# A change to a kernel

A Trainium2 kernel in raw Bass. Each change is traced through the code before it is run; then its result is given, and at the end why.

## The inputs

From the reference program:

~~~python
kernel_name = 'mk_decoder_postln_d2_seqx_r8_d598a5'
~~~

The reference program's inputs, by name, type and shape:

~~~text
x: float32 [32, 128, 128]
ctx_1024: float32 [32, 128, 128]
L0_attn_Wq: float32 [128, 128]
L0_attn_bq: float32 [128]
L0_attn_Wk: float32 [128, 128]
L0_attn_bk: float32 [128]
L0_attn_Wv: float32 [128, 128]
L0_attn_bv: float32 [128]
L0_attn_Wo: float32 [128, 128]
L0_attn_bo: float32 [128]
L0_attn_dist_scale: float32 []
L0_attn_W1: float32 [128, 512]
L0_attn_b1: float32 [512]
L0_attn_W2: float32 [512, 128]
L0_attn_b2: float32 [128]
L0_attn_ln1_g: float32 [128]
L0_attn_ln1_b: float32 [128]
L0_attn_ln2_g: float32 [128]
L0_attn_ln2_b: float32 [128]
L0_xattn_Wq: float32 [128, 128]
L0_xattn_bq: float32 [128]
L0_xattn_Wk: float32 [128, 128]
L0_xattn_bk: float32 [128]
L0_xattn_Wv: float32 [128, 128]
L0_xattn_bv: float32 [128]
L0_xattn_Wo: float32 [128, 128]
L0_xattn_bo: float32 [128]
L0_ffn_Wg: float32 [8, 128]
L0_ffn_W1: float32 [8, 256, 128]
L0_ffn_b1: float32 [8, 256]
L0_ffn_W2: float32 [8, 256, 128]
L0_ffn_b2: float32 [8, 256]
L0_ffn_W3: float32 [8, 128, 256]
L0_ffn_b3: float32 [8, 128]
L1_attn_w_qkv: float32 [128, 384]
L1_attn_w_proj: float32 [128, 128]
L1_attn_b_proj: float32 [128]
L1_xattn_Wi: float32 [128, 128]
L1_xattn_bi: float32 [128]
L1_xattn_Wg: float32 [128, 128]
L1_xattn_bg: float32 [128]
L1_xattn_A: float32 [128, 128]
L1_xattn_Bm: float32 [128, 128]
L1_xattn_Wo: float32 [128, 128]
L1_xattn_bo: float32 [128]
L1_xattn_decay: float32 [1, 16, 1]
L1_ffn_switch_w: float32 [128, 8]
L1_ffn_switch_b: float32 [8]
L1_ffn_w1: float32 [8, 128, 512]
L1_ffn_b1: float32 [8, 512]
L1_ffn_w2: float32 [8, 512, 128]
L1_ffn_b2: float32 [8, 128]
~~~

## The kernel

This version passes the check below. Parts that the changes do not touch are left out, as marked.

~~~python
from contextlib import ExitStack
import numpy as np
import concourse.bass as bass
from concourse import mybir
F32 = mybir.dt.float32
BF16 = mybir.dt.bfloat16
I32 = mybir.dt.int32
U32 = mybir.dt.uint32
ACT = mybir.ActivationFunctionType
ALU = mybir.AluOpType
AX = mybir.AxisListType
P = 128
BATCH = 32
SLOTS = 4
TURNS = BATCH // SLOTS
HEADS = 16
DH = P // HEADS
G = 4
VC = 32
SCALE = float(np.float32(1.0) / np.sqrt(np.float32(DH)))
EPS = 1e-5
MASKED = -1e30
WINDOW = 64
EXPERTS = 8
# ... lines 25 to 30 left out
class Chain:
    def __init__(self, eng, sem, turn, per_turn):
        self.eng, self.sem, self.turn, self.per_turn, self.count = eng, sem, turn, per_turn, 0
    def mark(self, ins):
        ins.then_inc(self.sem, 1)
        self.count += 1
        return self.sem, self.turn * self.per_turn + self.count
    def wait(self, step):
        self.eng.wait_ge(*step)
    def close(self):
        assert self.count == self.per_turn, f"per_turn should be {self.count}"
LEAD = 8
def give_leads(eng, ctx):
    for sem in ctx.led:
        eng.sem_inc(sem, LEAD)
class Phase(ExitStack):
# ... lines 47 to 50 left out
    def sem(self, name, lead=0):
        self.sems.append(self.nc.alloc_semaphore(name))
        if lead:
            self.led.append(self.sems[-1])
        return self.sems[-1]
# ... lines 56 to 58 left out
def stand_alone(eng, c):
    eng.sem_inc(c["stood"], 1)
def bcast(ap, n):
    return ap.unsqueeze(2).to_broadcast([ap.shape[0], ap.shape[1], n])
def repeat(ap, n):
    return ap.unsqueeze(1).to_broadcast([ap.shape[0], n, ap.shape[1]])
def tile_of(big, n):
    return big[:, bass.ds(n, 1), :].rearrange("p o a -> p (o a)")
def dram_tile(d, n):
    return d[bass.ds(n, 1)].rearrange("o p a -> (o p) a")
# ... lines 69 to 73 left out
ROWS = tuple((n, P) for n in ("a_bv", "a_bo", "a_b2", "ln1_g", "ln1_b", "ln2_g", "ln2_b", "x_bv", "x_bo", "l_bo")) + (
    ("iota8", EXPERTS), ("row_base", EXPERTS), ("gate1_b", EXPERTS), ("iota_tiles", TILES0), ("ds_col", 1))
PARTS = 4
def load_constants(nc, ctx, d):
    c = dict()
    loads = []
    def sb(name, shape, dt=F32):
        return ctx.enter_context(nc.sbuf_tensor("c_" + name, shape, dt))
# ... lines 82 to 88 left out
    for k in range(PARTS):
        part = slice(k * n // PARTS, (k + 1) * n // PARTS)
        loads.append((matrices[:, part], d["matrices"][:, part]))
    rows, n = packed("rows", ROWS)
    loads.append((rows[:], d["rows"].partition_broadcast(P)))
    c["a_w2"] = c["a_w2"].rearrange("p (k n) -> p k n", n=P)
    c["bias0"] = sb("bias0", [P, HEADS, P])
    loads.append((c["bias0"][:], d["head_mask"].partition_broadcast(P)))
    c["nds"] = sb("nds", [P, 1])
    c["zeros"] = sb("zeros", [P, P])
# ... lines 99 to 104 stand in the diff
    with Phase(nc) as inner:
        loaded = inner.sem("constants_loaded")
        nds_ready = inner.sem("nds_ready")
        made = inner.sem("constants_made")
        block = inner.enter_context(nc.Block())
        @block.sync
        def _(sp):
            for tile, src in loads[0::2]:
                sp.dma_start(tile, src).then_inc(loaded, 16)
        @block.scalar
        def _(act):
            for tile, src in loads[1::2]:
                act.dma_start(tile, src).then_inc(loaded, 16)
        @block.vector
        def _(dve):
            nc.vector.memset(c["zeros"][:], 0.0)
            nc.vector.memset(c["one_row"][:], 1.0)
            nc.vector.memset(c["ones"][:], 1.0)
# ... lines 123 to 128 stand in the diff
            dve.wait_ge(nds_ready, 1)
            nc.vector.scalar_tensor_tensor(out=c["bias0"][:], in0=repeat(c["dist"][:], HEADS), scalar=c["nds"][:],
                                           in1=c["bias0"][:], op0=ALU.mult, op1=ALU.add).then_inc(made, 1)
            dve.wait_ge(made, 1)
    return c
def attention_buffers(nc, ctx, tag, ps, rope=False):
    def sb(name, shape):
        return [ctx.enter_context(nc.sbuf_tensor(f"{tag}_{name}{s}", shape, F32)) for s in range(SLOTS)]
    def sem(name, lead=0):
        return ctx.sem(f"{tag}_{name}", lead)
    b = dict(ps=ps, **{name: sem(name) for name in (
        "k_done", "k_rotated", "qv_done", "k_ready", "v_ready", "scores_done", "scores_biased", "max_ready", "probs_ready",
        "probs_transposed", "probs_t_ready", "mixed", "mix_back", "rsum_ready",
        "mix_scaled", "mix_transposed", "mixT_ready", "attn_done")})
    b["mix_copied"] = [sem("mix_copied_even"), sem("mix_copied_odd")]
    b["qm"] = sb("q_by_place", [P, G, P])
    b["kg"] = sb("k_by_group", [P, G, P])
    b["va"] = sb("values", [P, HEADS, VC])
    if rope:
        b["turned"] = sb("q_k_turned", [P, 2, P])
    b["sc"] = sb("scores", [P, G, P])
    b["nmax"] = sb("neg_max", [P, G])
    b["pr"] = sb("probs", [P, G, P])
    b["pt"] = sb("probs_t", [P, G * P])
    b["ot"] = sb("mix_t", [P, G * P])
    b["rs"] = sb("rsum", [P, HEADS])
    b["mix"] = sb("mix", [P, P])
    b["mixT"] = sb("mixT", [P, P])
# ... lines 157 to 161 left out
        nc.tensor.matmul(b["ps"]["x"][s][:, 0:P], lhsT=w["wk"][:], rhs=src[s], start=True, stop=True)\
            .then_inc(b["k_done"], 1)
def pe_queries(nc, pe, b, w, q_src, kv_src, ready):
    for s in range(SLOTS):
# ... lines 166 to 172 left out
            nc.tensor.matmul(bank_y[:, 0:P], lhsT=w["wq"][:], rhs=q_src[s], start=True, stop=True)
            v = bank_y[:, P:2 * P]
        nc.tensor.matmul(v, lhsT=kv_src[s], rhs=w["wv"][:], start=True, stop=True).then_inc(b["qv_done"], 1)
def act_keys(nc, act, b, w, m):
    for s in range(SLOTS):
        act.wait_ge(b["k_rotated" if w["rope"] else "k_done"], m * SLOTS + (s + 1))
        src = b["turned"][s][:, 1, :] if w["rope"] else b["ps"]["x"][s][:, 0:P]
        for g in range(G):
            last = nc.scalar.activation(b["kg"][s][:, g, :], src, ACT.Identity, bias=w["bk_by_group"][:, g:g + 1],
                                        scale=w["mask_k"][:, g:g + 1])
        last.then_inc(b["k_ready"], 1)
def dve_queries(nc, dve, b, w, m, chain, slots=range(SLOTS)):
    for s in slots:
        dve.wait_ge(b["qv_done"], m * SLOTS + (s + 1))
        bank_x, bank_y = b["ps"]["x"][s], b["ps"]["y"][s]
        if w["rope"]:
            both = bank_y[:].rearrange("p (a u) -> p a u", u=P)
            nc.vector.tensor_tensor(b["pr"][s][:, 0:2, :], both[:, 0:2, :], repeat(w["cos"][:], 2), ALU.mult)
            step = chain.mark(nc.vector.tensor_tensor(b["pr"][s][:, 2:4, :], both[:, 2:4, :], repeat(w["sin"][:], 2), ALU.mult))
            chain.wait(step)
            nc.vector.tensor_tensor(b["turned"][s][:], b["pr"][s][:, 0:2, :], b["pr"][s][:, 2:4, :], ALU.add)\
                .then_inc(b["k_rotated"], 1)
            nc.vector.tensor_copy(b["va"][s][:, :, 0:DH], bank_x[:, 0:P].rearrange("p (h d) -> p h d", d=DH))
# ... lines 196 to 201 left out
            nc.vector.tensor_tensor(b["va"][s][:, :, 0:DH], bank_y[:, P:2 * P].rearrange("p (h d) -> p h d", d=DH),
                                    w["bv"][:].rearrange("p (h d) -> p h d", d=DH), ALU.add).then_inc(b["v_ready"], 1)
def pe_attention(nc, pe, b, w, m, first=None, first_mix=None, beside=None):
    bank_x, bank_y = b["ps"]["x"], b["ps"]["y"]
    def mix(j, s):
# ... lines 207 to 214 left out
    def scores(j, s):
# ... lines 216 to 222 left out
    def turn(j, s):
        pe.wait_ge(b["probs_ready"], m * UNITS + (SLOTS * j + s + 1))
        for g in range(G):
            last = nc.tensor.transpose(bank_x[s][:, g * P:(g + 1) * P], b["pr"][s][:, g, :], w["ident"][:])
        last.then_inc(b["probs_transposed"], 1)
# ... lines 228 to 241 left out
            last = nc.tensor.transpose(bank_x[s][:, j * P:(j + 1) * P], b["ot"][s][:, j * P:(j + 1) * P], w["ident"][:])
# ... lines 243 to 245 left out
        nc.tensor.transpose(bank_y[s][:, 0:P], b["mix"][s][:], w["ident"][:]).then_inc(b["mix_transposed"], 1)
    for s in range(SLOTS):
        pe.wait_ge(b["mixT_ready"], m * SLOTS + (s + 1))
        nc.tensor.matmul(bank_y[s][:, P:2 * P], lhsT=b["mixT"][s][:], rhs=w["wo"][:],
                         start=True, stop=True).then_inc(b["attn_done"], 1)
def act_attention(nc, act, b, m, beside=None):
    for k in range(UNITS + 1):
        if k < UNITS:
            s = k % SLOTS
            act.wait_ge(b["max_ready"], m * UNITS + (k + 1))
            for g in range(G):
                last = nc.scalar.activation(b["pr"][s][:, g, :], b["sc"][s][:, g, :], ACT.Exp,
                                            bias=b["nmax"][s][:, g:g + 1], scale=1.0)
# ... lines 259 to 273 left out
def dve_attention(nc, dve, b, w, m, chain, beside=None):
    for k in range(UNITS):
        j, s = k // SLOTS, k % SLOTS
        dve.wait_ge(b["scores_done"], m * UNITS + (k + 1))
        bias = w["bias"][:, G * j:G * j + G, :] if w["bias_by_head"] else repeat(w["bias"][:], G)
        nc.vector.tensor_tensor(b["sc"][s][:], b["ps"]["x"][s][:].rearrange("p (g u) -> p g u", g=G), bias,
                                ALU.add).then_inc(b["scores_biased"], 1)
        dve.wait_ge(b["scores_biased"], m * UNITS + (k + 1))
        nc.vector.tensor_reduce(b["nmax"][s][:], b["sc"][s][:], AX.X, ALU.max, negate=True)\
# ... lines 283 to 287 left out
        nc.vector.tensor_copy(b["ot"][s][:], b["ps"]["y"][s][:]).then_inc(b["mix_copied"][1], 1)
    for s in range(SLOTS):
        dve.wait_ge(b["mix_back"], m * SLOTS + (s + 1))
        mixed = b["ps"]["x"][s][:].rearrange("p (h c) -> p h c", c=VC)
        nc.vector.reciprocal(b["rs"][s][:], mixed[:, :, DH]).then_inc(b["rsum_ready"], 1)
        mixed = b["ps"]["x"][s][:].rearrange("p (j g c) -> p j g c", c=VC, j=G)
        dve.wait_ge(b["rsum_ready"], m * SLOTS + (s + 1))
        nc.vector.tensor_tensor(b["mix"][s][:].rearrange("p (g j d) -> p j g d", g=G, j=G), mixed[:, :, :, 0:DH],
                                b["rs"][s][:].rearrange("p (j g) -> p j g", g=G).unsqueeze(3).to_broadcast([P, G, G, DH]),
                                ALU.mult).then_inc(b["mix_scaled"], 1)
def norm_buffers(nc, ctx, tag, c):
    def sb(name, shape):
        return ctx.enter_context(nc.sbuf_tensor(f"{tag}_{name}", shape, F32))
    return dict(c=c, stats=[sb(f"stats{s}", [P, 6]) for s in range(SLOTS)], mv=sb("mean_var", [P, SLOTS, 2]),
                ve=sb("var_eps", [P, SLOTS]), rstd=sb("rstd", [P, SLOTS]),
                var_ready=ctx.sem(f"{tag}_var_ready"), rstd_ready=ctx.sem(f"{tag}_rstd_ready"))
def dve_norm_begin(nc, dve, n, chain, src, src_step, gain=None):
    steps = list(src_step)
    for s in range(SLOTS):
        chain.wait(steps[s])
        steps[s] = chain.mark(nc.vector.bn_stats(n["stats"][s][:], src[s]))
# ... lines 309 to 311 left out
        steps[s] = chain.mark(nc.vector.bn_aggr(n["mv"][:, s, :], n["stats"][s][:]))
    chain.wait(steps[-1])
    nc.vector.tensor_scalar_add(n["ve"][:], n["mv"][:, :, 1], EPS).then_inc(n["var_ready"], 1)
# ... lines 315 to 319 left out
def dve_norm_end(nc, dve, n, chain, index, src, steps, dst, offset=None, free=None, done=None):
    steps = list(steps)
    dve.wait_ge(n["rstd_ready"], index + 1)
    for s in range(SLOTS):
        if free:
            free(s)
        if offset:
            chain.wait(steps[s])
            ins = nc.vector.scalar_tensor_tensor(out=dst[s], in0=src[s], scalar=n["rstd"][:, s:s + 1], in1=offset[s],
                                                 op0=ALU.mult, op1=ALU.add)
        else:
            ins = nc.vector.tensor_scalar(dst[s], src[s], n["mv"][:, s, 0:1], n["rstd"][:, s:s + 1],
                                          ALU.subtract, ALU.mult)
# ... lines 333 to 338 left out
def dve_norm(nc, dve, n, chain, index, src, src_step, dst, affine=None, free=None, done=None):
    gain, offset = affine or (None, None)
    steps = dve_norm_begin(nc, dve, n, chain, src, src_step, gain)
    return dve_norm_end(nc, dve, n, chain, index, src, steps, dst, offset, free, done)
def pool_norm(nc, pool, n, c, index):
    pool.wait_ge(n["var_ready"], index + 1)
    nc.gpsimd.tensor_tensor(n["rstd"][:], n["ve"][:], c["minus_half"][:], ALU.pow).then_inc(n["rstd_ready"], 1)
def banks(nc, ctx, tag):
    def by_slot(name):
        return [ctx.enter_context(nc.psum_tensor(f"{tag}_bank_{name}{s}", [P, 512], F32)) for s in range(SLOTS)]
    return dict(x=by_slot("x"), y=by_slot("y"))
LOGITS, COUNTS = 2, 3
def route_buffers(nc, ctx, tag, picks):
    def sb(name, shape, dt=F32):
        return ctx.enter_context(nc.sbuf_tensor(f"{tag}_{name}", shape, dt))
    def sem(name, lead=0):
        return ctx.sem(f"{tag}_{name}", lead)
    return dict(picks=picks, logits=sb("logits", [P, SLOTS, EXPERTS]), top=sb("top", [P, SLOTS, 8]),
                at=sb("at", [P, SLOTS, 8], U32), at_f=sb("at_f", [P, SLOTS, 8]),
                hot=[sb(f"hot{q}", [P, SLOTS, EXPERTS]) for q in range(picks)],
                any=sb("any", [P, SLOTS, EXPERTS], BF16), place=sb("place", [P, SLOTS, EXPERTS]),
                put=[sb(f"put{q}", [P, SLOTS, EXPERTS]) for q in range(picks)],
                row_u=sb("row_u", [P, SLOTS, picks], U32), gap=sb("gap", [P, SLOTS, EXPERTS]),
# ... lines 362 to 367 left out
        last = nc.tensor.matmul(bank[LOGITS][:, s * EXPERTS:(s + 1) * EXPERTS], lhsT=xT[s], rhs=gate[:],
                                start=True, stop=True)
# ... lines 370 to 374 left out
        for before in range(s):
# ... lines 376 to 388 left out
        step = chain.mark(nc.vector.tensor_copy(r["logits"][:], logits))
    else:
        step = chain.mark(nc.vector.tensor_tensor(r["logits"][:], logits, repeat(gate_bias[:], SLOTS), ALU.add))
    chain.wait(step)
    stand_alone(dve, c)
    steps = [chain.mark(nc.vector.max(r["top"][:, s, :], r["logits"][:, s, :])) for s in range(SLOTS)]
# ... lines 395 to 397 left out
        step = chain.mark(nc.vector.max_index(r["at"][:, s, :], r["top"][:, s, :], r["logits"][:, s, :]))
# ... lines 399 to 403 left out
        step = chain.mark(nc.vector.tensor_tensor(r["hot"][q][:], repeat(c["iota8"][:], SLOTS),
                                                  r["at_f"][:, :, q:q + 1].to_broadcast(wide), ALU.is_equal))
# ... lines 406 to 453 left out
        def sb(name, shape, dt=F32):
            return [ctx.enter_context(nc.sbuf_tensor(f"e_{name}{s}", shape, dt)) for s in range(SLOTS)]
        def sem(name, lead=0):
            return ctx.sem("e_" + name, lead)
# ... lines 458 to 487 left out
            def load(i, s):
                sp.dma_start(xin[s][:], dram_tile(d["x"], i * SLOTS + s)).then_inc(x_loaded[s], 16)
                sp.dma_start(cin[s][:], dram_tile(d["ctx"], i * SLOTS + s)).then_inc(x_loaded[s], 16)
# ... lines 491 to 514 left out
            def front(i):
                for s in range(SLOTS):
                    pe.wait_ge(x_loaded[s], i * 32 + 32)
                    nc.tensor.transpose(ps["x"][s][:, 0:P], xin[s][:], c["ident"][:])
                    nc.tensor.transpose(ps["x"][s][:, P:2 * P], cin[s][:], c["ident"][:]).then_inc(x_transposed, 1)
                pe_keys(nc, pe, b, wa, xT, lambda s: pe.wait_ge(xT_ready, i * SLOTS + (s + 1)))
                pe_queries(nc, pe, b, wa, xT, xT, lambda s: pe.wait_ge(cross_joined, LEAD + i * SLOTS))
# ... lines 522 to 564 left out
            def front(i):
                for s in range(SLOTS):
                    act.wait_ge(x_transposed, i * SLOTS + (s + 1))
                    act.wait_ge(ctx_saved[s], LEAD + i * 16)
                    nc.scalar.activation(xc[s][:], ps["x"][s][:, 0:2 * P], ACT.Copy).then_inc(xT_ready, 1)
                act_keys(nc, act, b, wa, i * 2)
# ... lines 571 to 672 left out
        def sb(name, shape, dt=F32):
            return ctx.enter_context(nc.sbuf_tensor(f"{tag}_{name}", shape, dt))
        def sem(name, lead=0):
            return ctx.sem(f"{tag}_{name}", lead)
# ... lines 677 to 737 left out
    def sb(name, shape):
        return ctx.enter_context(nc.sbuf_tensor(name + tag, shape, F32))
# ... lines 740 to 747 left out
def phase_experts(nc, c, keep, kept, e, tag, gated, sorted_rows, out_rows, loaded):
    with Phase(nc) as ctx:
        def sb(name, shape, dt=F32):
            return [ctx.enter_context(nc.sbuf_tensor(f"{tag}_{name}{s}", shape, dt)) for s in range(SLOTS)]
        def sem(name, lead=0):
            return ctx.sem(f"{tag}_{name}", lead)
# ... lines 754 to 765 left out
        tiles = kept["tiles"]
# ... lines 767 to 773 left out
        def _(sp):
            give_leads(sp, ctx)
            def load(i, k):
                if not (isinstance(i, int) and i * SLOTS + k < SLOTS):
                    sp.wait_ge(rows_transposed, i * SLOTS + (k - SLOTS + 1))
                row = sp.value_load(kept["tile_row"][0:1, bass.ds(i * SLOTS + k, 1)], min_val=0,
                                    max_val=EXPERTS * REGION - P)
                sp.dma_start(rows[k % SLOTS][:], sorted_rows[bass.ds(row, P), :]).then_inc(rows_loaded[k % SLOTS], 16)
# ... lines 782 to 796 left out
        def _(pe):
            def turned(i, k):
# ... lines 799 to 848 left out
        def _(dve):
# ... lines 850 to 856 left out
            def gated_by(i, k):
                if gated:
                    dve.wait_ge(act_ready, i * SLOTS + (k + 1))
                    nc.vector.tensor_tensor(h[k % SLOTS][:, 0:FF0], h[k % SLOTS][:, 0:FF0], pre[k % SLOTS][:, FF0:2 * FF0],
                                            ALU.mult).then_inc(h_ready, 1)
# ... lines 862 to 903 left out
            def turn(i):
                for s in range(SLOTS):
                    act.wait_ge(pre_ready, i * SLOTS + (s + 1))
                    if gated:
                        nc.scalar.activation(h[s][:, 0:FF0], pre[s][:, 0:FF0], ACT.Silu).then_inc(act_ready, 1)
                    else:
                        nc.scalar.activation(h[s][:], pre[s][:], ACT.Gelu_apprx_tanh).then_inc(h_ready, 1)
# ... lines 911 to 913 left out
def gather_buffers(nc, ctx, tag, picks, sets=1):
    def sb(name, shape, dt=F32):
        return [ctx.enter_context(nc.sbuf_tensor(f"{tag}_{name}{h}", shape, dt)) for h in range(sets)]
    return dict(picks=picks, rows=sb("g_rows", [P, SLOTS, picks], U32), weights=sb("g_weights", [P, SLOTS, picks]),
                y=[[[ctx.enter_context(nc.sbuf_tensor(f"{tag}_g_y{h}_{q}_{s}", [P, P], F32)) for s in range(SLOTS)]
                    for q in range(picks)] for h in range(sets)],
                rows_ready=ctx.sem(f"{tag}_g_rows_ready"),
                gathered=[[ctx.sem(f"{tag}_g_gathered{h}_{s}") for s in range(SLOTS)] for h in range(sets)])
def pool_gather(nc, pool, g, c, kept, turn, src, h=0):
    nc.gpsimd.tensor_copy(g["weights"][h][:], kept["weights"][:, bass.ds(turn * SLOTS, SLOTS), :])
    nc.gpsimd.tensor_copy(g["rows"][h][:], kept["out_rows"][:, bass.ds(turn * SLOTS, SLOTS), :]).then_inc(g["rows_ready"], 1)
    pool.wait_ge(g["rows_ready"], turn + 1)
    stand_alone(pool, c)
    for s in range(SLOTS):
        for q in range(g["picks"]):
# ... lines 929 to 1110 stand in the diff
    with Phase(nc) as ctx:
        def sb(name, shape, dt=F32):
            return ctx.enter_context(nc.sbuf_tensor("n_" + name, shape, dt))
        def sem(name, lead=0):
            return ctx.sem("n_" + name, lead)
        gates, drive = sb("gates", [P, P, BATCH]), sb("drive", [P, P, BATCH])
        wi, wg, wa, wb = (sb(n, [P, P]) for n in ("wi", "wg", "wa", "wb"))
        bi, bg, decay = (sb(n, [P, 1]) for n in ("bi", "bg", "decay"))
        squares = sb("squares", [P, BATCH, P])
        mem, kept, inp, gate, part, blend = ([sb(f"{n}{k}", [P, CHUNK * P]) for k in range(2)]
                                                 for n in ("mem", "kept", "inp", "gate", "part", "blend"))
        gated = [sb(f"gated{k}", [P, BATCH]) for k in range(2)]
        pi, pg, pc = ([ctx.enter_context(nc.psum_tensor(f"n_{n}{k}", [P, 512], F32)) for k in range(2)]
# ... lines 1124 to 1138 left out
        def _(sp):
# ... lines 1140 to 1144 left out
            for k in range(CHUNKS):
                sp.dma_start(squares[:, k * CHUNK:(k + 1) * CHUNK, :],
                             scr["ctxT"][k * CHUNK:(k + 1) * CHUNK].rearrange("b p t -> p b t")).then_inc(ctx_loaded[k], 16)
        @block.vector
        def _(dve):
            nc.vector.memset(gated[0][:], 0.0).then_inc(gated_ready, 1)
            dve.wait_ge(w_loaded, 16 * 7)
            def memory(k):
# ... lines 1153 to 1161 left out
                nc.vector.tensor_tensor(kept[k % 2][:], mem[k % 2][:],
                                        xT_all[:, k * CHUNK:(k + 1) * CHUNK, :].rearrange("p b t -> p (b t)"),
                                        ALU.mult).then_inc(kept_ready, 1)
            def blended(k):
# ... lines 1166 to 1168 left out
                nc.vector.tensor_tensor(part[k % 2][:], gate[k % 2][:], inp[k % 2][:], ALU.mult).then_inc(part_ready, 1)
# ... lines 1170 to 1280 left out
        def sb(name, shape, dt=F32):
            return ctx.enter_context(nc.sbuf_tensor(f"p_{name}", shape, dt))
        def sem(name, lead=0):
            return ctx.sem("p_" + name, lead)
# ... lines 1285 to 1351 left out
            def turn(i):
                act.wait_ge(x6_transposed, i + 1)
                nc.scalar.activation(x6T[:].rearrange("p s t -> p (s t)"), x6_bank[:], ACT.Copy).then_inc(x6T_ready, 1)
                act_route(nc, act, r, i)
# ... lines 1356 to 1408 left out
        def sb(name, shape, dt=F32):
            return [ctx.enter_context(nc.sbuf_tensor(f"f_{name}{s}", shape, dt)) for s in range(SLOTS)]
        def sem(name, lead=0):
            return ctx.sem("f_" + name, lead)
# ... lines 1413 to 1422 left out
            def load(i, h):
                for s in range(SLOTS):
                    sp.dma_start(x6[h][s][:], dram_tile(scr["x6"], i * SLOTS + s)).then_inc(x6_loaded[h][s], 16)
# ... lines 1426 to 1444 left out
            def gather(i, h):
                pool_gather(nc, pool, g, c, keep["route1"], i, scr["expert_out1"], h)
# ... lines 1447 to 1532 left out
    def sb(name, shape, dt=F32):
        return ctx.enter_context(nc.sbuf_tensor("keep_" + name, shape, dt))
# ... lines 1535 to 1568 left out
def kernel(**inputs):
# ... lines 1570 to 1573 left out
    dram = {name: nc.dram_tensor("in_" + name, a.shape, mybir.dt.from_np(a.dtype), kind="ExternalInput").ap()
# ... lines 1575 to 1579 left out
~~~

## The check

Each version is built for the chip and then run in the instruction-level simulator with its race detector on. The run must end, and the outputs must be finite and agree with the reference within bounds. A version can fail by a data race, a semaphore race, a deadlock, NaN or inf, wrong values, a read of memory that it has not written, or a refusal by the build. The simulator fills memory that was never written with NaN and refuses most reads of bytes that still belong to an earlier tile.

## Change 1, to the kernel above

~~~diff
--- before.py
+++ after.py
@@ -99,6 +99,9 @@
     c["one_row"] = sb("one_row", [P, EXPERTS])
     c["tri"] = sb("tri", [P, P], BF16)
     c["ones"] = sb("ones", [P, P], BF16)
+    c["ident_bf"] = sb("ident_bf", [P, P], BF16)
+    c["causal_bf"] = sb("causal_bf", [P, P], BF16)
+    c["rope"] = sb("rope", [P, G, P])
     c["minus_half"] = sb("minus_half", [P, SLOTS])
     c["a_bk_by_group"], c["x_bk_by_group"] = sb("a_bk_by_group", [P, G]), sb("x_bk_by_group", [P, G])
     c["stood"] = nc.alloc_semaphore("stood")
@@ -123,6 +126,10 @@
             nc.vector.memset(c["minus_half"][:], -0.5)
             dve.wait_ge(loaded, 16 * len(loads))
             nc.vector.tensor_copy(c["tri"][:], c["tri_f"][:])
+            nc.vector.tensor_copy(c["ident_bf"][:], c["ident"][:])
+            nc.vector.tensor_copy(c["causal_bf"][:], c["causal"][:])
+            nc.vector.tensor_copy(c["rope"][:, 0:2, :], repeat(c["cos"][:], 2))
+            nc.vector.tensor_copy(c["rope"][:, 2:4, :], repeat(c["sin"][:], 2))
             nc.vector.tensor_scalar(c["a_bk_by_group"][:], c["mask_k"][:], c["a_bk"][:], None, ALU.mult)
             nc.vector.tensor_scalar(c["x_bk_by_group"][:], c["mask_k"][:], c["x_bk"][:], None, ALU.mult)
             nc.vector.tensor_scalar_mul(c["nds"][:], c["ds_col"][:], -SCALE).then_inc(nds_ready, 1)
@@ -929,182 +936,267 @@
             nc.gpsimd.indirect_dma_start(out=g["y"][h][q][s][:], out_offset=None, in_=src,
                                          in_offset=bass.IndirectOffsetOnAxis(ap=g["rows"][h][:, s, q:q + 1], axis=0))\
                 .then_inc(g["gathered"][h][s], 16)
-LINKS3 = 24
+def due(tick, offset):
+    n, rest = divmod(tick - offset, G)
+    return n if rest == 0 and 0 <= n < BATCH else None
+def ring(nc, ctx, name, shape, n, dt=F32):
+    return [ctx.enter_context(nc.sbuf_tensor(f"{name}_{k}", shape, dt)) for k in range(n)]
+UNITS_ALL = BATCH * G
 def phase_decode(nc, c, d, keep, scr, xT_all, experts1):
     with Phase(nc) as ctx:
-        def sb(name, shape, dt=F32):
-            return [ctx.enter_context(nc.sbuf_tensor(f"d_{name}{s}", shape, dt)) for s in range(SLOTS)]
-        def sem(name, lead=0):
-            return ctx.sem("d_" + name, lead)
-        ps = banks(nc, ctx, "d")
-        b = attention_buffers(nc, ctx, "d", ps, rope=True)
-        nrm = norm_buffers(nc, ctx, "d", c)
-        g = gather_buffers(nc, ctx, "d", 2)
-        w = dict(wq=c["l_wq"], wqp=c["l_wqp"], wk=c["l_wk"], wkp=c["l_wkp"], wv=c["l_wv"], wo=c["l_wo"], bias=c["causal"], bk_by_group=c["zeros"],
-                  bias_by_head=False, rope=True, ident=c["ident"], mask_q=c["mask_q"], mask_k=c["mask_k"],
-                  cos=c["cos"], sin=c["sin"])
-        x3, sub4, x4, x4T, x4_bo = sb("x3", [P, P]), sb("sub4", [P, P]), sb("x4", [P, P]), sb("x4T", [P, P]), sb("x4_bo", [P, P])
-        sub5, x5 = sb("sub5", [P, P]), sb("x5", [P, P])
-        x3_loaded = [sem(f"x3_loaded{s}") for s in range(SLOTS)]
-        joined, x4_ready, x4_transposed, x4T_ready = sem("joined"), sem("x4_ready"), sem("x4_transposed"), sem("x4T_ready")
-        x4_bo_ready, attn_joined = sem("x4_bo_ready"), sem("attn_joined", LEAD)
-        x5_ready, x5_transposed, x5T_ready = sem("x5_ready"), sem("x5_transposed"), sem("x5T_ready")
-        dve_step, first_step, buffers_set = sem("dve_step"), sem("first_step"), sem("buffers_set")
+        def sem(name):
+            return ctx.sem("d_" + name)
+        def tiles(name, shape, n=2):
+            return ring(nc, ctx, "d_" + name, shape, n)
+        def bank(name):
+            return ctx.enter_context(nc.psum_tensor(f"d_bank_{name}", [P, 512], F32))
+        route = keep["route0"]
+        quad = ctx.enter_context(nc.psum_tensor("d_bank_scores", [P, G, 512], F32))
+        turned_bank, mix_bank, vec_bank, act_bank = bank("turned"), bank("mix"), bank("vec"), bank("act")
+        y = [tiles("first", [P, P], 4), tiles("second", [P, P], 4)]
+        x3, sub4, x4, x4T, x4_bo = (tiles("x3", [P, P], 4), tiles("sub4", [P, P]), tiles("x4", [P, P]), tiles("x4T", [P, P]),
+                                    tiles("x4_bo", [P, P], 5))
+        halves, qk, k_place, va = (tiles("halves", [P, G, P]), tiles("q_k_rotated", [P, 2, P]), tiles("k_by_place", [P, G, P]),
+                                   tiles("values", [P, HEADS, VC], 3))
+        nmax, sc, pr, pt = tiles("neg_max", [P, G]), tiles("scores", [P, G, P]), tiles("probs", [P, G, P]), tiles("probs_t", [P, G * P])
+        ot, rs, mix, mixT = tiles("mix_t", [P, G * P]), tiles("rsum", [P, HEADS]), tiles("mix", [P, P]), tiles("mixT", [P, P])
+        sub5, x5 = tiles("sub5", [P, P]), tiles("x5", [P, P])
+        stats, mv = tiles("stats", [P, 6], 4), tiles("mean_var", [P, 2], 8)
+        ve, rstd = tiles("var_eps", [P, 1], 8), tiles("rstd", [P, 1], 8)
+        x3_loaded, gathered = [sem(f"x3_loaded{k}") for k in range(4)], [sem(f"gathered{k}") for k in range(4)]
+        joined4, x4_ready, x4_transposed, x4T_ready, x4_bo_ready = (
+            sem("joined4"), sem("x4_ready"), sem("x4_transposed"), sem("x4T_ready"), sem("x4_bo_ready"))
+        qk_done, v_done, halves_ready, v_ready, rotated, k_ready = (
+            sem("qk_done"), sem("v_done"), sem("halves_ready"), sem("v_ready"), sem("rotated"), sem("k_ready"))
+        scores_done, max_ready, shifted, probs_ready, probs_turned, probs_t_ready, mixed = (
+            sem("scores_done"), sem("max_ready"), sem("shifted"), sem("probs_ready"), sem("probs_turned"), sem("probs_t_ready"),
+            sem("mixed"))
+        mix_copied, mix_back, rsum_ready, mix_scaled, mix_turned, mixT_ready, attn_done = (
+            sem("mix_copied"), sem("mix_back"), sem("rsum_ready"), sem("mix_scaled"), sem("mix_turned"), sem("mixT_ready"),
+            sem("attn_done"))
+        joined5, x5_ready, x5_turned, x5T_ready = sem("joined5"), sem("x5_ready"), sem("x5_turned"), sem("x5T_ready")
+        var4_ready, rstd4_ready, var5_ready, rstd5_ready = (sem("var4_ready"), sem("rstd4_ready"), sem("var5_ready"),
+                                                            sem("rstd5_ready"))
+        links, buffers_set = sem("links"), sem("buffers_set")
         block = ctx.enter_context(nc.Block())
+        FIRST, LAST = -17, UNITS_ALL + 12
+        TICKS = range(FIRST, LAST)
         @block.sync
         def _(sp):
-            give_leads(sp, ctx)
-            def load(i):
-                for s in range(SLOTS):
-                    sp.dma_start(x3[s][:], dram_tile(scr["x3"], i * SLOTS + s)).then_inc(x3_loaded[s], 16)
-            load(0)
-            sp.wait_ge(joined, SLOTS)
+            def load(b):
+                if b >= 4:
+                    sp.wait_ge(joined4, b - 3)
+                sp.dma_start(x3[b % 4][:], dram_tile(scr["x3"], b)).then_inc(x3_loaded[b % 4], 16)
+            for b in range(4):
+                load(b)
+            sp.wait_ge(joined4, 1)
             load_experts(sp, keep, experts1, d, ("s_w1", "s_w2", "s_b1", "s_b2"))
-            with sp.Fori(0, TURNS - 1) as i:
-                sp.wait_ge(joined, i * SLOTS + SLOTS)
-                load(i + 1)
+            for b in range(4, BATCH):
+                load(b)
         @block.gpsimd
         def _(pool):
-            def gather(i):
-                pool_gather(nc, pool, g, c, keep["route0"], i, scr["expert_out0"])
-            def with_bias(i):
-                for s in range(SLOTS):
-                    pool.wait_ge(x4_ready, i * SLOTS + (s + 1))
-                    pool.wait_ge(attn_joined, LEAD + i * SLOTS)
-                    nc.gpsimd.tensor_tensor(x4_bo[s][:], x4[s][:], c["l_bo"][:], ALU.add).then_inc(x4_bo_ready, 1)
-            gather(0)
-            pool_norm(nc, pool, nrm, c, 0)
-            with_bias(0)
-            pool.wait_ge(joined, SLOTS)
-            stand_alone(pool, c)
-            gather(1)
-            with pool.Fori(0, TURNS - 1) as i:
-                pool_norm(nc, pool, nrm, c, i * 2 + 1)
-                pool.wait_ge(joined, i * SLOTS + 2 * SLOTS)
-                stand_alone(pool, c)
-                gather(i + 2)
-                pool_norm(nc, pool, nrm, c, i * 2 + 2)
-                with_bias(i + 1)
-            pool_norm(nc, pool, nrm, c, 2 * TURNS - 1)
-            for s in range(SLOTS):
-                pool.wait_ge(g["gathered"][0][s], 32 * (TURNS + 1))
+            def gather(b):
+                if b >= 4:
+                    pool.wait_ge(joined4, b - 3)
+                for q in range(2):
+                    nc.gpsimd.indirect_dma_start(out=y[q][b % 4][:], out_offset=None, in_=scr["expert_out0"],
+                                                 in_offset=bass.IndirectOffsetOnAxis(ap=route["out_rows"][:, b, q:q + 1], axis=0))\
+                        .then_inc(gathered[b % 4], 16)
+            for tick in TICKS:
+                if (b := due(tick, -8)) is not None:
+                    pool.wait_ge(var4_ready, b + 1)
+                    nc.gpsimd.tensor_tensor(rstd[b % 4][:], ve[b % 4][:], c["minus_half"][:, 0:1], ALU.pow)\
+                        .then_inc(rstd4_ready, 1)
+                if (b := due(tick, 9)) is not None:
+                    pool.wait_ge(var5_ready, b + 1)
+                    nc.gpsimd.tensor_tensor(rstd[4 + b % 4][:], ve[4 + b % 4][:], c["minus_half"][:, 0:1], ALU.pow)\
+                        .then_inc(rstd5_ready, 1)
+                if (b := due(tick, -3)) is not None:
+                    pool.wait_ge(halves_ready, b + 1)
+                    nc.gpsimd.tensor_tensor(qk[b % 2][:], halves[b % 2][:, 0:2, :], halves[b % 2][:, 2:4, :], ALU.add)\
+                        .then_inc(rotated, 1)
+                    pool.wait_ge(rotated, b + 1)
+                    nc.gpsimd.tensor_tensor(k_place[b % 2][:], repeat(qk[b % 2][:, 1, :], G), bcast(c["mask_q"][:], P), ALU.mult)\
+                        .then_inc(k_ready, 1)
+                if (b := due(tick, -6)) is not None:
+                    pool.wait_ge(x4_ready, b + 1)
+                    if b >= 5:
+                        pool.wait_ge(joined5, b - 4)
+                    nc.gpsimd.tensor_tensor(x4_bo[b % 5][:], x4[b % 2][:], c["l_bo"][:], ALU.add).then_inc(x4_bo_ready, 1)
+                if (b := due(tick, -17)) is not None:
+                    gather(b)
         @block.tensor
         def _(pe):
-            def front(i):
-                for s in range(SLOTS):
-                    pe.wait_ge(x4_ready, i * SLOTS + (s + 1))
-                    nc.tensor.transpose(ps["x"][s][:, 0:P], x4[s][:], c["ident"][:]).then_inc(x4_transposed, 1)
-                def ready(s):
-                    pe.wait_ge(x4T_ready, i * SLOTS + (s + 1))
-                    pe.wait_ge(attn_joined, LEAD + i * SLOTS)
-                pe_queries(nc, pe, b, w, [t[:] for t in x4T], [t[:] for t in x4T], ready)
-            def x5_turned(i, s, after_front):
-                pe.wait_ge(x5_ready, i * SLOTS + (s + 1))
-                if after_front:
-                    pe.wait_ge(b["v_ready"], i * SLOTS + (SLOTS + s + 1))
-                nc.tensor.transpose(ps["y"][s][:, 0:P], x5[s][:], c["ident"][:]).then_inc(x5_transposed, 1)
-            def turn(i, first, last):
-                if first:
-                    pe_attention(nc, pe, b, w, i)
-                else:
-                    pe_attention(nc, pe, b, w, i, first_mix=lambda s: pe.wait_ge(x5T_ready, (i - 1) * SLOTS + (s + 1)),
-                                 beside=lambda k: k < SLOTS and x5_turned(i - 1, k, True))
-                if not last:
-                    front(i + 1)
+            def mask(b, g):
+                nc.tensor.matmul(quad[:, g, :], lhsT=c["ident_bf"][:], rhs=repeat(c["causal_bf"][:], G), start=True, stop=False)
+            def scores(b):
+                pe.wait_ge(k_ready, b + 1)
+                for g in range(G):
+                    rows = slice(32 * g, 32 * g + 32)
+                    last = nc.tensor.matmul(quad[:, g, :], lhsT=qk[b % 2][rows, 0, :],
+                                            rhs=k_place[b % 2][rows, :, :].rearrange("p j u -> p (j u)"), start=False, stop=True)
+                last.then_inc(scores_done, 1)
+            def turn(u):
+                pe.wait_ge(probs_ready, u + 1)
+                for j in range(G):
+                    last = nc.tensor.transpose(turned_bank[:, j * P:(j + 1) * P], pr[u % 2][:, j, :], c["ident"][:])
+                last.then_inc(probs_turned, 1)
+            def weigh(u):
+                b, g = divmod(u, G)
+                pe.wait_ge(probs_t_ready, u + 1)
+                if g == 0:
+                    pe.wait_ge(v_ready, b + 1)
+                    if b:
+                        pe.wait_ge(mix_copied, b)
+                for j in range(G):
+                    last = nc.tensor.matmul(mix_bank[32 * j:32 * j + VC, g * P:(g + 1) * P], lhsT=va[b % 3][:, G * g + j, :],
+                                            rhs=pt[u % 2][:, j * P:(j + 1) * P], start=True, stop=True)
+                last.then_inc(mixed, 1)
             pe.wait_ge(buffers_set, 2)
-            front(0)
-            turn(0, True, False)
-            with pe.Fori(0, TURNS - 2) as i:
-                turn(i + 1, False, False)
-            turn(TURNS - 1, False, True)
-            for s in range(SLOTS):
-                x5_turned(TURNS - 1, s, False)
+            for g in range(G):
+                mask(0, g)
+            for tick in TICKS:
+                b, g = divmod(tick, G)
+                if 1 <= tick <= UNITS_ALL:
+                    weigh(tick - 1)
+                if g == G - 1 and 0 <= b + 1 < BATCH:
+                    if b >= 0:
+                        for bank in range(G):
+                            pe.wait_ge(shifted, b * G + bank + 1)
+                            mask(b + 1, bank)
+                    scores(b + 1)
+                if 0 <= tick < UNITS_ALL:
+                    turn(tick)
+                if (n := due(tick, -6)) is not None:
+                    pe.wait_ge(x4_ready, n + 1)
+                    if n:
+                        pe.wait_ge(v_ready, n)
+                    if n >= 5:
+                        pe.wait_ge(x5T_ready, n - 4)
+                    nc.tensor.transpose(act_bank[:, 0:P], x4[n % 2][:], c["ident"][:]).then_inc(x4_transposed, 1)
+                if (n := due(tick, 5)) is not None:
+                    pe.wait_ge(mix_copied, n + 1)
+                    pe.wait_ge(halves_ready, min(n + 3, BATCH))
+                    for k in range(G):
+                        last = nc.tensor.transpose(vec_bank[:, k * P:(k + 1) * P], ot[n % 2][:, k * P:(k + 1) * P], c["ident"][:])
+                    last.then_inc(mix_back, 1)
+                if (n := due(tick, 6)) is not None:
+                    pe.wait_ge(mix_scaled, n + 1)
+                    pe.wait_ge(x4T_ready, min(n + 4, BATCH))
+                    nc.tensor.transpose(act_bank[:, P:2 * P], mix[n % 2][:], c["ident"][:]).then_inc(mix_turned, 1)
+                if (n := due(tick, 7)) is not None:
+                    pe.wait_ge(mixT_ready, n + 1)
+                    nc.tensor.matmul(vec_bank[:, 0:P], lhsT=mixT[n % 2][:], rhs=c["l_wo"][:], start=True, stop=True)\
+                        .then_inc(attn_done, 1)
+                if (n := due(tick, -4)) is not None:
+                    pe.wait_ge(x4T_ready, n + 1)
+                    if 1 <= n < 3:
+                        pe.wait_ge(halves_ready, n)
+                    if n >= 3:
+                        pe.wait_ge(joined5, n - 2)
+                        pe.wait_ge(mixT_ready, n - 2)
+                    for k, name in enumerate(("l_wq", "l_wk", "l_wqp", "l_wkp")):
+                        last = nc.tensor.matmul(vec_bank[:, k * P:(k + 1) * P], lhsT=c[name][:], rhs=x4T[n % 2][:],
+                                                start=True, stop=True)
+                    last.then_inc(qk_done, 1)
+                    nc.tensor.matmul(act_bank[:, 0:P], lhsT=x4T[n % 2][:], rhs=c["l_wv"][:], start=True, stop=True)\
+                        .then_inc(v_done, 1)
+                if (n := due(tick, 11)) is not None:
+                    pe.wait_ge(x5_ready, n + 1)
+                    pe.wait_ge(v_ready, min(n + 4, BATCH))
+                    nc.tensor.transpose(act_bank[:, 0:P], x5[n % 2][:], c["ident"][:]).then_inc(x5_turned, 1)
         @block.scalar
         def _(act):
-            def front(i):
-                for s in range(SLOTS):
-                    act.wait_ge(x4_transposed, i * SLOTS + (s + 1))
-                    nc.scalar.activation(x4T[s][:], ps["x"][s][:, 0:P], ACT.Copy).then_inc(x4T_ready, 1)
-                act_keys(nc, act, b, w, i)
-            def x5T_kept(i, s):
-                act.wait_ge(x5_transposed, i * SLOTS + (s + 1))
-                nc.scalar.activation(tile_of(xT_all, i * SLOTS + s), ps["y"][s][:, 0:P], ACT.Copy).then_inc(x5T_ready, 1)
-            def turn(i, first, last):
-                act_attention(nc, act, b, i, None if first else lambda k: k < SLOTS and x5T_kept(i - 1, k))
-                if not last:
-                    front(i + 1)
-            front(0)
-            turn(0, True, False)
-            with act.Fori(0, TURNS - 2) as i:
-                turn(i + 1, False, False)
-            turn(TURNS - 1, False, True)
-            for s in range(SLOTS):
-                x5T_kept(TURNS - 1, s)
+            for tick in TICKS:
+                if 0 <= tick < UNITS_ALL:
+                    act.wait_ge(shifted, tick + 1)
+                    nc.scalar.activation(pr[tick % 2][:], sc[tick % 2][:], ACT.Exp).then_inc(probs_ready, 1)
+                if 1 <= tick <= UNITS_ALL:
+                    act.wait_ge(probs_turned, tick)
+                    nc.scalar.activation(pt[(tick - 1) % 2][:], turned_bank[:], ACT.Copy).then_inc(probs_t_ready, 1)
+                if (b := due(tick, 4)) is not None:
+                    act.wait_ge(mixed, G * b + G)
+                    nc.scalar.activation(ot[b % 2][:], mix_bank[:], ACT.Copy).then_inc(mix_copied, 1)
+                if (b := due(tick, -5)) is not None:
+                    act.wait_ge(x4_transposed, b + 1)
+                    nc.scalar.activation(x4T[b % 2][:], act_bank[:, 0:P], ACT.Copy).then_inc(x4T_ready, 1)
+                if (b := due(tick, 7)) is not None:
+                    act.wait_ge(mix_turned, b + 1)
+                    nc.scalar.activation(mixT[b % 2][:], act_bank[:, P:2 * P], ACT.Copy).then_inc(mixT_ready, 1)
+                if (b := due(tick, -3)) is not None:
+                    act.wait_ge(v_done, b + 1)
+                    act.wait_ge(buffers_set, 2)
+                    nc.scalar.activation(va[b % 3][:, :, 0:DH], act_bank[:, 0:P].rearrange("p (h d) -> p h d", d=DH), ACT.Copy)\
+                        .then_inc(v_ready, 1)
+                if (b := due(tick, 12 - 1)) is not None:
+                    act.wait_ge(x5_turned, b + 1)
+                    nc.scalar.activation(xT_all[:, b, :], act_bank[:, 0:P], ACT.Copy).then_inc(x5T_ready, 1)
             act.wait_ge(x5T_ready, BATCH)
         @block.vector
         def _(dve):
-            for s in range(SLOTS):
-                last = nc.vector.memset(b["va"][s][:], 0.0)
+            for k in range(3):
+                last = nc.vector.memset(va[k][:], 0.0)
             last.then_inc(buffers_set, 1)
             dve.wait_ge(buffers_set, 1)
-            for s in range(SLOTS):
-                last = nc.vector.memset(b["va"][s][:, :, DH:DH + 1], 1.0)
+            for k in range(3):
+                last = nc.vector.memset(va[k][:, :, DH:DH + 1], 1.0)
             last.then_inc(buffers_set, 1)
-            sub4_all, sub5_all = [t[:] for t in sub4], [t[:] for t in sub5]
-            def first_expert(i, chain, s):
-                dve.wait_ge(x3_loaded[s], i * 16 + 16)
-                dve.wait_ge(g["gathered"][0][s], i * 32 + 32)
-                return chain.mark(nc.vector.scalar_tensor_tensor(
-                    out=sub4[s][:], in0=g["y"][0][0][s][:], scalar=g["weights"][0][:, s, 0:1], in1=x3[s][:],
-                    op0=ALU.mult, op1=ALU.add))
-            def second_expert(i, chain, step, s):
-                chain.wait(step)
-                nc.vector.scalar_tensor_tensor(
-                    out=sub4[s][:], in0=g["y"][0][1][s][:], scalar=g["weights"][0][:, s, 1:2], in1=sub4[s][:],
-                    op0=ALU.mult, op1=ALU.add).then_inc(joined, 1)
-                return joined, i * SLOTS + (s + 1)
-            def x4_made(i, chain, index, steps):
-                def x4_free(s):
-                    if not isinstance(i, int):
-                        dve.wait_ge(x4_bo_ready, i * SLOTS)
-                dve_norm_end(nc, dve, nrm, chain, index, sub4_all, steps, [t[:] for t in x4], free=x4_free,
-                             done=(x4_ready, i, 0))
-            def turn(i, last):
-                chain = Chain(dve, dve_step, i, LINKS3)
-                steps = [None] * SLOTS
-                def next_x4(k):
-                    nonlocal steps
-                    if 2 <= k < 2 + SLOTS:
-                        steps[k - 2] = first_expert(i + 1, chain, k - 2)
-                    elif 2 + SLOTS <= k < 2 + 2 * SLOTS:
-                        steps[k - 2 - SLOTS] = second_expert(i + 1, chain, steps[k - 2 - SLOTS], k - 2 - SLOTS)
-                    elif k == 2 + 2 * SLOTS:
-                        steps = dve_norm_begin(nc, dve, nrm, chain, sub4_all, steps)
-                    elif k == 4 + 2 * SLOTS:
-                        x4_made(i + 1, chain, i * 2 + 1, steps)
-                dve_attention(nc, dve, b, w, i, chain, None if last else next_x4)
-                joins = []
-                for s in range(SLOTS):
-                    dve.wait_ge(b["attn_done"], i * SLOTS + (s + 1))
-                    dve.wait_ge(x4_bo_ready, i * SLOTS + (s + 1))
-                    nc.vector.tensor_tensor(sub5[s][:], ps["y"][s][:, P:2 * P], x4_bo[s][:], ALU.add).then_inc(attn_joined, 1)
-                    joins.append((attn_joined, LEAD + i * SLOTS + (s + 1)))
-                joins = dve_norm_begin(nc, dve, nrm, chain, sub5_all, joins)
-                if not last:
-                    dve_queries(nc, dve, b, w, i + 1, chain)
-                dve_norm_end(nc, dve, nrm, chain, 2 * TURNS - 1 if last else i * 2 + 2, sub5_all, joins,
-                             [t[:] for t in x5], done=(x5_ready, i, 0))
-                if not last:
-                    chain.close()
-            chain = Chain(dve, first_step, 0, 0)
-            steps = [first_expert(0, chain, s) for s in range(SLOTS)]
-            steps = [second_expert(0, chain, steps[s], s) for s in range(SLOTS)]
-            steps = dve_norm_begin(nc, dve, nrm, chain, sub4_all, steps)
-            x4_made(0, chain, 0, steps)
-            dve_queries(nc, dve, b, w, 0, chain)
-            with dve.Fori(0, TURNS - 1) as i:
-                turn(i, False)
-            turn(TURNS - 1, True)
+            chain = Chain(dve, links, 0, 0)
+            def statistics(k, src, slot, ready):
+                chain.wait(chain.mark(nc.vector.bn_stats(stats[k][:], src)))
+                chain.wait(chain.mark(nc.vector.bn_aggr(mv[slot][:], stats[k][:])))
+                nc.vector.tensor_scalar_add(ve[slot][:], mv[slot][:, 1:2], EPS).then_inc(ready, 1)
+            for tick in TICKS:
+                if (b := due(tick, 8)) is not None:
+                    dve.wait_ge(attn_done, b + 1)
+                    dve.wait_ge(x4_bo_ready, b + 1)
+                    nc.vector.tensor_tensor(sub5[b % 2][:], vec_bank[:, 0:P], x4_bo[b % 5][:], ALU.add).then_inc(joined5, 1)
+                    dve.wait_ge(joined5, b + 1)
+                    statistics(2 + b % 2, sub5[b % 2][:], 4 + b % 4, var5_ready)
+                if (b := due(tick, -3)) is not None:
+                    dve.wait_ge(qk_done, b + 1)
+                    if b >= 2:
+                        dve.wait_ge(rotated, b - 1)
+                    nc.vector.tensor_tensor(halves[b % 2][:], vec_bank[:].rearrange("p (a u) -> p a u", u=P), c["rope"][:],
+                                            ALU.mult).then_inc(halves_ready, 1)
+                if 0 <= tick < UNITS_ALL:
+                    b, g = divmod(tick, G)
+                    dve.wait_ge(scores_done, b + 1)
+                    bank = quad[:, g, :].rearrange("p (j u) -> p j u", j=G)
+                    nc.vector.tensor_reduce(nmax[tick % 2][:], bank, AX.X, ALU.max, negate=True).then_inc(max_ready, 1)
+                    dve.wait_ge(max_ready, tick + 1)
+                    if tick >= 2:
+                        dve.wait_ge(probs_ready, tick - 1)
+                    nc.vector.tensor_tensor(sc[tick % 2][:], bank, bcast(nmax[tick % 2][:], P), ALU.add).then_inc(shifted, 1)
+                if (b := due(tick, 6)) is not None:
+                    dve.wait_ge(mix_back, b + 1)
+                    nc.vector.reciprocal(rs[b % 2][:], vec_bank[:].rearrange("p (h c) -> p h c", c=VC)[:, :, DH])\
+                        .then_inc(rsum_ready, 1)
+                    dve.wait_ge(rsum_ready, b + 1)
+                    nc.vector.tensor_tensor(mix[b % 2][:].rearrange("p (h d) -> p h d", d=DH),
+                                            vec_bank[:].rearrange("p (h c) -> p h c", c=VC)[:, :, 0:DH],
+                                            bcast(rs[b % 2][:], DH), ALU.mult).then_inc(mix_scaled, 1)
+                if (b := due(tick, 10)) is not None:
+                    dve.wait_ge(rstd5_ready, b + 1)
+                    nc.vector.tensor_scalar(x5[b % 2][:], sub5[b % 2][:], mv[4 + b % 4][:, 0:1], rstd[4 + b % 4][:],
+                                            ALU.subtract, ALU.mult).then_inc(x5_ready, 1)
+                if (b := due(tick, -9)) is not None:
+                    dve.wait_ge(x3_loaded[b % 4], (b // 4) * 16 + 16)
+                    dve.wait_ge(gathered[b % 4], (b // 4) * 32 + 32)
+                    chain.wait(chain.mark(nc.vector.scalar_tensor_tensor(
+                        out=sub4[b % 2][:], in0=y[0][b % 4][:], scalar=route["weights"][:, b, 0:1], in1=x3[b % 4][:],
+                        op0=ALU.mult, op1=ALU.add)))
+                    nc.vector.scalar_tensor_tensor(
+                        out=sub4[b % 2][:], in0=y[1][b % 4][:], scalar=route["weights"][:, b, 1:2], in1=sub4[b % 2][:],
+                        op0=ALU.mult, op1=ALU.add).then_inc(joined4, 1)
+                    dve.wait_ge(joined4, b + 1)
+                    statistics(b % 2, sub4[b % 2][:], b % 4, var4_ready)
+                if (b := due(tick, -7)) is not None:
+                    dve.wait_ge(rstd4_ready, b + 1)
+                    if b >= 2:
+                        dve.wait_ge(x4_bo_ready, b - 1)
+                    nc.vector.tensor_scalar(x4[b % 2][:], sub4[b % 2][:], mv[b % 4][:, 0:1], rstd[b % 4][:],
+                                            ALU.subtract, ALU.mult).then_inc(x4_ready, 1)
 CHUNK = 4
 CHUNKS = BATCH // CHUNK
 def phase_recurrent(nc, c, d, scr, xT_all, states):
~~~

### Trace

1. Hunks in order.
 - Constants: new `ident_bf`, `causal_bf` (BF16 [P,P]) and `rope` ([P,G,P]).
 - Vector block: four `tensor_copy` after `dve.wait_ge(loaded, ...)` fill them.
 - `phase_decode` is rewritten: `LINKS3`, `Fori`, `give_leads`, `stand_alone` and `pool_gather` go, and an unrolled tick schedule from -17 to 139 comes in. PSUM: `quad` (4 banks), `turned_bank`, `mix_bank`, `vec_bank`, `act_bank`. Rings of 2 to 8, and new semaphores from `x3_loaded` to `links`.

2. Are the new constants written before use? All four copies follow the `loaded` wait, precede `made`, and run on DVE, which ends with `dve.wait_ge(made, 1)`. The phase closes before decode. `rope` = cos,cos,sin,sin matches the weight order `l_wq, l_wk, l_wqp, l_wkp`, so halves 0:2 plus 2:4 give q and k. In order.

3. PSUM totals 4+4 = 8 banks of 2 KiB: full, not over. SBUF cannot be totalled, because other buffers are in left-out lines. Operand legality: gpsimd touches no PSUM (`halves`, `qk`, `k_place`, `x4_bo`, `ve` are SBUF). Each DVE op has one PSUM input.

4. Accumulation. `mask(b,g)` has `start=True` on all 512 columns of bank g, and `scores` then adds with `start=False`. The Trainium skill's PSUM page says a first matmul clears the whole bank in the quadrants written; nothing else writes bank g between the two, so the add is sound. The `scores` row tiles g go to different banks g. `mask(b+1, bank)` waits `shifted >= 4b+bank+1`, so DVE has read the bank.

5. Values. Bank g column block j is head 4g+j; `weigh` uses `va[:, G*g+j, :]` into partitions 32j, column block g. Transposing block g gives columns g*128+32j+c, which is `(h c)` with h=4g+j. Consistent. Where SCALE sits among the masks is left out; only `mask_q` is applied now, and the printed lines do not decide it.

6. Unit pipeline. `turn(u)` overwrites `turned_bank` after `weigh(u-1)` waited `probs_t_ready >= u`. `pr[u%2]` is rewritten after ACT waited `probs_turned >= u-1`. `sc` waits `probs_ready >= tick-1`. `mix_bank` waits `mix_copied >= b`. `va` has three slots, and `v_done` for b (tick 4b-4) follows `weigh` of b-3 (tick 4b-8). These close.

7. Deadlock? At tick 4b+3 PE waits for `shifted` 4b+4, which DVE gives in the same tick from scores already issued; `k_ready` b+2 comes from pool tick 4b+1, fed by `qk_done` at PE tick 4b. First trip: scores(0) at tick -1, qk(0) at -4, x4 at -7. No cycle appears.

8. Loads: `x3` and `y` refills wait `joined4 >= b-3`; `gathered` takes 32 per turn and the next pair is issued only after its join. Closed.

9. `vec_bank` is shared: PE writes qk(n) at tick 4n-4, mix_back(n) at 4n+5 and attn(n) at 4n+7; DVE reads halves, mix and sub5 (tick 4b+8). Middle trip: the transposes of mix_back(n) overwrite columns 0:P that `sub5(n-1)` reads. Their waits are only `mix_copied, n + 1` and `halves_ready, min(n + 3, BATCH)`. What orders them after `joined5`? For n=10, tick 45, qk(12) at tick 44 waited `joined5 >= 10`, so sub5(9) is done. Closed while qk exists, that is up to qk(31) at tick 120.

10. Tail, n=30, tick 125: no qk(32). But `weigh(124)` at PE tick 125 waits `probs_t_ready >= 125`, which goes back through `probs_ready` to `shifted` 125, made in DVE tick 124 after sub5(29), which DVE itself waited for. Ordered by that chain.

11. Tail, n=31, tick 129. attn(30) writes at PE tick 127. Its reader is DVE tick 128 (8+120): `tensor_tensor(sub5[0], vec_bank[:, 0:P], x4_bo[0], ...)`, incrementing `joined5` to 31. PE after attn(30): x5 transpose 29 (waits `x5_ready` 30, DVE tick 126), then tick 128 `weigh(127)` (waits `probs_t_ready` 128, back to `shifted` 128 from DVE tick 127). Tick 129 has no weigh, since `1 <= tick <= UNITS_ALL` ends at 128. Then mix_back(31) waits `mix_copied` 32 (ACT tick 128, fed by `mixed` 128) and `halves_ready` 32, long met.
 None of these lies after DVE tick 128: no reduce exists in that tick for a later wait to stand on. So four transposes writing all of `vec_bank` and DVE's read of its columns 0:P are unordered. That is a write after read without an edge, and a same-bank PE-write against DVE-read, which the Trainium skill's PSUM page calls a collision. In time DVE probably finishes first, as ACT still has two 512-column copies to do, but nothing enforces it.

12. `act_bank`, same question. Normally the x4 transpose n waits `x5T_ready >= n-4` and `v_ready >= n`; qk waits `mixT_ready`. Tail: x5 transpose 30 at tick 131 writes columns 0:P, and ACT tick 131 reads them into `xT_all[:, 30, :]`. x5 transpose 31 at tick 135 waits `x5_ready` 32 and `v_ready` 32. `x5_ready` 32 comes from DVE tick 134, from `rstd5_ready` (pool), from `var5_ready`, from `attn_done` 32 at PE tick 131. The last signal from ACT behind these waits is `mixT_ready` 32, at tick 131, before x5T(30) in that tick. No wait on `x5T_ready` 31 exists, so the write over columns 0:P against that read is also unordered. For x5 transpose 30 against x5T(29), attn(31) in the same tick has waited `mixT_ready` 32, from ACT tick 131, which follows x5T(29) (tick 127): ordered.

13. Remaining rings, briefly. `x4[b%2]` is rewritten after `x4_bo_ready` and, through `qk_done` in the same DVE tick, after the PE transpose. `x4_bo` has five slots with `joined5`. `rstd` slots are rewritten after `var*_ready`, which follows the DVE use. `xT_all` is drained by `x5T_ready, BATCH`.

14. Weighing. The steady state holds; both gaps lie in the drain of the pipeline, where waits carried by later qk and x4 work no longer exist. The first met is mix_back(31) against sub5(30) on `vec_bank`, then x5 transpose 31 against x5T(30) on `act_bank`. Values would likely survive on the usual timing, but a detector that goes by semaphore order should report the missing edge. The forecast is a data race; the main doubt is whether the detector judges by order or by overlap in time.

Verdict before the run: it fails with a data race (chance of passing: 23 in 100).

### Result

The version failed with a data race.

~~~text
PsumBankConflict: PSUM bank conflict (core 0): PE WRITE(d_bank_vec) and the earlier DVE READ(d_bank_vec) both use PSUM bank 6, partitions 0-31, and nothing orders them: the earlier instruction is DVE instruction #2751 and engine PE is only synchronized with DVE instructions through #2750.
Prior Instruction I-10398 : DVE TensorTensor wait:S[d_x4_bo_ready]>=31 out=[dt.float32@d_sub5_0_set:[[128, 128], [1, 128]]] in=[dt.float32@d_bank_vec_set:[[512, 128], [1, 128]], dt.float32@d_x4_bo_0_set:[[128, 128], [1, 128]]] op=AluOpType.add  update:S[d_joined5]++1
Current Instruction I-7873 :  PE Matmult wait:S[d_halves_ready]>=32 out=[dt.float32@d_bank_vec_set:[[512, 128], [1, 128]]] in=[dt.float32@c_matrices_set:[[3745, 128], [1, 128]], dt.float32@d_mix_t_1_set:[[512, 128], [1, 128]]] start_tensor_calc=True stop_tensor_calc=True is_transpose=True tile_size=(128, 128) tile_position=(0, 0) 
~~~

## Trying a fix

Step 11 found it: PE's first `mix_back` transpose for n=31 writes `d_bank_vec`, while DVE #2751, the sub5 add for 30, reads it; PE is synchronized only through #2750. Each transpose must wait for the preceding `joined5`. Step 12's `act_bank` gap likewise needs the preceding `x5T_ready`.

~~~diff
--- before.py
+++ after.py
@@ -1078,4 +1078,6 @@
                     pe.wait_ge(mix_copied, n + 1)
                     pe.wait_ge(halves_ready, min(n + 3, BATCH))
+                    if n:
+                        pe.wait_ge(joined5, n)
                     for k in range(G):
                         last = nc.tensor.transpose(vec_bank[:, k * P:(k + 1) * P], ot[n % 2][:, k * P:(k + 1) * P], c["ident"][:])
@@ -1105,4 +1107,6 @@
                     pe.wait_ge(x5_ready, n + 1)
                     pe.wait_ge(v_ready, min(n + 4, BATCH))
+                    if n:
+                        pe.wait_ge(x5T_ready, n)
                     nc.tensor.transpose(act_bank[:, 0:P], x5[n % 2][:], c["ident"][:]).then_inc(x5_turned, 1)
         @block.scalar
~~~

For n=31 the waits become `joined5` 31 and `x5T_ready` 31, exactly the two missing reads. No cycle appears: sub5(n-1) stands at DVE tick 4n+4 before PE tick 4n+5, and x5T(n-1) at ACT tick 4n+7 before PE tick 4n+11. No buffer or semaphore is added. Values, left-out mask scaling and later phases remain unproved, but the rest of the drain recounts as ordered, so a pass is likely. Chance of passing: 88 in 100.

The patched version passed the check.

The run confirms that no race is left for the checker to report; the patched version was not run on a chip. The patch cures the fault. Try 1's "Each transpose must wait" is too wide: for n=1 to 30 the transposes were already ordered, so the added waits supply missing order at n=31 alone and give up no needed overlap. One `joined5` wait there would also mend `vec_bank`. No run tested the `joined5` hunk without the `x5T_ready` hunk, so no message shows the need for the latter; it rests on the recount of step 12.

## Why change 1 failed

Before the drain, the qk matmuls' `joined5, n - 2` protected these lines, and for n=30 `shifted` through `weigh` did. The deciding rule is the message's, and the Trainium skill's PSUM page agrees: a TensorE write and a VectorE read of one bank and quadrant at once collide and the read can be wrong. A chip is thus exposed; the failing version was not run on one.

The trace in hindsight. Step 11 decided it, with the right batches and ticks. The message also settles step 14's doubt: the checker goes by order, not by overlap in time. Step 3 has false words, "Each DVE op has one PSUM input"; it is at most one, since the `sub4` and `x5` operations read SBUF alone. Step 12's second race recounts as real, but no message names it; the patched version closes it with `pe.wait_ge(x5T_ready, n)`. Step 5 left SCALE to unprinted lines and step 3 the SBUF total; the pass bears out both for the simulator's check.

To carry over. When a software-pipelined schedule shares one PSUM bank, redo the ordering for the last batches: a `min(n + 3, BATCH)` wait saturates, and waits carried by later batches' work are gone in the drain.
